# A change to a kernel

A Trainium2 kernel in raw Bass. Each change is traced through the code before it is run; then its result is given, and at the end why.

## The inputs

From the reference program:

~~~python
kernel_name = 'mk_recurrent_d2_jaxref_r4_3d0aa8'
~~~

The reference program's inputs, by name, type and shape:

~~~text
L0_attn_x: float32 [4, 2048, 256]
L0_attn_Ws: float32 [16, 256]
L0_attn_bs: float32 [16]
L0_attn_Wi: float32 [16, 256]
L0_attn_bi: float32 [16]
L0_attn_Wo: float32 [256, 16]
L0_attn_bo: float32 [256]
L0_attn_Wg: float32 [256, 256]
L0_attn_bg: float32 [256]
L0_attn_ln_w: float32 [256]
L0_attn_ln_b: float32 [256]
L0_attn_A: float32 [16, 16]
L0_ffn_Win: float32 [256, 64]
L0_ffn_bin_: float32 [64]
L0_ffn_W1: float32 [64, 16]
L0_ffn_b1: float32 [64, 16]
L0_ffn_W2: float32 [64, 16]
L0_ffn_b2: float32 [64]
L0_ffn_Wout: float32 [64, 256]
L0_ffn_bout: float32 [256]
L1_attn_Wq: float32 [256, 256]
L1_attn_bq: float32 [256]
L1_attn_Wk: float32 [256, 256]
L1_attn_bk: float32 [256]
L1_attn_Wv: float32 [256, 256]
L1_attn_bv: float32 [256]
L1_ffn_wg: float32 [256, 8]
L1_ffn_w1: float32 [8, 256, 1024]
L1_ffn_b1: float32 [8, 1024]
L1_ffn_w2: float32 [8, 1024, 256]
L1_ffn_b2: float32 [8, 256]
~~~

## The kernel

This version passes the check below. Parts that the changes do not touch are left out, as marked.

~~~python
from contextlib import ExitStack
import concourse.bass as bass
from concourse import mybir
P = 128
B, S, D = 4, 2048, 256
KD = D // P
N = B * S
NT = S // P
M, INNER = 64, 16
NR = INNER // 2
NS = 16
GRP = 32
L = 16
SWEEPS = 3
NCH = S // L
CPT = P // L
BANK = 512
H, DK = 16, 16
E, TOPK = 8, 2
HID = 1024
HT = HID // P
CAP = TOPK * N // E
# ... lines 23 to 25 left out
EPS = 1e-5
FIRST = 4
# ... lines 28 to 36 left out
I32 = mybir.dt.int32
# ... lines 38 to 41 left out
AX = mybir.AxisListType
# ... lines 43 to 74 left out
def laid_out(a):
    import numpy as np
    def rows(w):
        return w.reshape(KD, P, -1).transpose(1, 0, 2).reshape(P, -1)
# ... lines 79 to 82 left out
    first = np.zeros((P, W_ALL), np.float32)
# ... lines 84 to 95 left out
    for at, name in ((W_W1, "L0_ffn_W1"), (W_B1, "L0_ffn_b1"), (W_W2, "L0_ffn_W2")):
# ... lines 97 to 101 left out
        first[r, W_BS] = a["L0_attn_bs"]
        first[r, W_BI] = a["L0_attn_bi"]
# ... lines 104 to 114 left out
def program(nc, args):
    v = Shared()
    v.consts, v.x, v.first_w, v.raw_w, v.late_w, v.ew1, v.ew2, v.eb2, v.out = args
    v.xn3_dram = nc.dram_tensor("xn3_rows", [N, D + E], F32, kind="Internal").ap()
    v.y_dram = nc.dram_tensor("expert_sums", [N + CAP, D], F32, kind="Internal").ap()
    stack = ExitStack()
    with stack:
        def sb(name, shape, dt=F32, at=stack):
# ... lines 123 to 129 stand in the diff
        v.iota = v.cst[:, C_IOTA:C_IOTA + P]
        v.prod_st = sb("prod_st", [P, NT, B * D])
        v.x_st = sb("x_st", [P, NT, B * D])
        v.logit_st = sb("logit_st", [P, B, NT, E])
        v.b1t = sb("b1t", [P, (E + 1) * HT])
        v.late_in = v.sem("late_in")
        front = stack.enter_context(ExitStack())
        late = sb("late", [P, L_B1], at=front)
# ... lines 138 to 141 left out
        v.wo_pad = late[:, L_WO:L_WO + B * D].rearrange("p (b d) -> p b d", b=B)
        v.at_blk = late[:, L_AT:L_AT + P]
        v.h_st = sb("h_st", [P, L, NCH], at=front)
        early = stack.enter_context(ExitStack())
        first = sb("first", [P, W_ALL], at=early)
        v.first = first
        v.wu = first[:, W_WU:W_WU + KD * P].rearrange("p (k n) -> p k n", k=KD)
        v.wgate = first[:, W_WG:W_WG + KD * D].rearrange("p (k d) -> p k d", k=KD)
        v.win2 = first[:, W_WIN:W_WIN + KD * P].rearrange("p (k m) -> p k m", k=KD)
        v.woa = first[:, W_WOA:W_WOA + D]
        v.bgate = first[:, W_BG:W_BG + D]
        v.w1c = first[:, W_W1:W_W1 + NR]
        v.u_bias = sb("u_bias", [P, 1], at=early)
        v.bb = sb("bb", [P, NR], at=early)
        v.nbb = sb("nbb", [P, NR], at=early)
        v.dsum = sb("dsum", [P, NR, M], at=early)
        v.gconst = sb("gconst", [P, 1], at=early)
# ... lines 159 to 164 stand in the diff
        early.close()
        attend(nc, v)
        front.close()
        with ExitStack() as back:
            v.idx = sb("idx", [P, E * CAP // P + 2 * BLK], I32, at=back)
            v.dst = sb("dst", [P, E * CAP // P + 2 * BLK], I32, at=back)
            v.raw = sb("raw", [P, 2, KD * HID], at=back)
# ... lines 172 to 176 left out
def prepare(nc, v):
    ident, cst = v.ident, v.cst
    with ExitStack() as c:
        def sb(name, shape, dt=F32):
            return c.enter_context(nc.sbuf_tensor(name, shape, dt))
        def psum(name, shape):
            return c.enter_context(nc.psum_tensor(name, shape, F32))
        sem = v.sem
# ... lines 185 to 195 left out
        first = v.first
# ... lines 197 to 207 left out
        u_done = sem("p_u_done")
        g_done = sem("p_g_done")
        k_done = sem("p_k_done")
        bout_step = sem("p_bout_step")
        with nc.Block() as block:
            @block.sync
            def _(sp):
                sp.dma_start(cst[:, :], v.consts).then_inc(cst_in, 16)
# ... lines 216 to 231 stand in the diff
                pool.memset(v.bout3[:, :], 0.0).then_inc(bout_step, 1)
                pool.wait_ge(raw_in, 16)
                pool.tensor_copy(part3[:, 0, :], bout).then_inc(bout_step, 1)
                for n in range(1, 3):
                    pool.wait_ge(bout_step, 2 * n)
                    pool.tensor_tensor(bout, bout, part3[:, n - 1, :], ALU.subtract).then_inc(bout_step, 1)
# ... lines 238 to 243 left out
            def _(pe):
                pe.wait_ge(first_in, 16)
                pe.wait_ge(lnb_ready, 1)
                for k in range(KD):
                    last = pe.matmul(pg[:, 0:D], lnb_b[:, k, :], v.wgate[:, k, :], start=(k == 0), stop=(k == KD - 1))
                last.then_inc(g_done, 1)
                pe.wait_ge(raw_sum, 1)
                for k in range(KD):
                    last = pe.matmul(pu[:, 0:1], wi[:, k, :], lnb[:, k:k + 1], start=(k == 0), stop=(k == KD - 1))
                last.then_inc(u_done, 1)
                pe.wait_ge(wbs_ready, 1)
                pe.matmul(pk[0:M, 0:1], sel[:, :], wbs[:, :], start=True, stop=True).then_inc(k_done, 1)
            @block.vector
            def _(dve):
                link = sem("p_link")
                done = [0]
                def linked(ins):
                    done[0] += 1
                    ins.then_inc(link, 1)
# ... lines 263 to 270 left out
                dve.tensor_tensor(wi, wi, v.wu, ALU.add).then_inc(raw_sum, 1)
# ... lines 272 to 277 left out
                dve.tensor_reduce(wbs[:, :], wb[:, :], AX.X, ALU.add).then_inc(wbs_ready, 1)
# ... lines 279 to 282 left out
                dve.tensor_tensor(v.bgate, v.bgate, pg[:, 0:D], ALU.add)
                for k in range(KD):
                    dve.tensor_scalar(v.wgate[:, k, :], v.wgate[:, k, :], lnw[:, k:k + 1], None, ALU.mult)
                dve.wait_ge(u_done, 1)
                linked(dve.scalar_tensor_tensor(v.u_bias[:, :], pu[:, 0:1], first[:, W_BS:W_BS + 1],
                                                first[:, W_BI:W_BI + 1], ALU.add, ALU.add))
# ... lines 289 to 303 stand in the diff
            body(i, u, 4)
    for i in (NT // 2 - 2, NT // 2 - 1):
        for u in range(2):
# ... lines 307 to 312 stand in the diff
        def psum(name, shape):
# ... lines 314 to 354 stand in the diff
        low_ready = sem("a_low_ready")
        high_ready = sem("a_high_ready")
        kan_done = sem("a_kan_done")
        gT_ready = sem("a_gT_ready")
# ... lines 359 to 523 stand in the diff
                        pe.wait_ge(high_ready, HALF * t + r + 1)
# ... lines 525 to 598 stand in the diff
                pe.nop()
            @block.scalar
            def _(act):
                def sweep(n):
                    for l in range(L):
# ... lines 604 to 631 stand in the diff
    PAIR0 = [0, 4, 7, 9]
    PV = 2 * B - 1
    with ExitStack() as c:
        def sb(name, shape, dt=F32):
            return c.enter_context(nc.sbuf_tensor(name, shape, dt))
        def psum(name, shape):
            return c.enter_context(nc.psum_tensor(name, shape, F32))
        sem = v.sem
        hs = [sb(f"c_hs{n}", [P, CPT, L]) for n in range(2)]
        xn = [sb(f"c_xn{n}", [P, B, D]) for n in range(2)]
        xnT = sb("c_xnT", [P, KD, BANK])
# ... lines 643 to 651 left out
        st = sb("c_st", [P, B, 6])
        mv = sb("c_mv", [P, B, 2])
        ta = sb("c_ta", [P, B])
        r1 = sb("c_r1", [P, B])
        mhalf = sb("c_mhalf", [P, B])
        eps = sb("c_eps", [P, B])
# ... lines 658 to 661 left out
        pT = psum("c_pT", [P, KD, BANK])
# ... lines 663 to 665 left out
        passed = sem("c_passed")
        open_ = sem("c_open")
# ... lines 668 to 674 left out
        stats = sem("c_stats")
        rchain = sem("c_rchain")
        r_ready = sem("c_r_ready")
        xn_ready = sem("c_xn_ready")
        xn_out = [sem(f"c_xn_out{n}") for n in range(2)]
        t_done = sem("c_t_done")
        t_evac = sem("c_t_evac")
# ... lines 682 to 684 left out
        q_done = sem("c_q_done")
# ... lines 686 to 700 left out
        with nc.Block() as block:
            @block.sync
            def _(sp):
                for s in xn_out:
                    sp.sem_inc(s, 16)
                rows = v.xn3_dram.rearrange("(b t p) d -> t p b d", b=B, p=P)
                with sp.Fori(0, NT // 2) as i:
                    for u in range(2):
                        t = 2 * i + u
                        sp.wait_ge(xn_ready, t + 1)
                        sp.dma_start(rows[t][:, :, 0:D], xn[u][:, :, :]).then_inc(xn_out[u], 16)
                for u in range(2):
                    sp.wait_ge(xn_out[u], 16 * NT // 2 + 16)
                sp.wait_ge(lg_out, 16 * NT)
            @block.gpsimd
            def _(pool):
                pool.sem_inc(pv_step, PV + 1)
                for n, (t, value) in enumerate(((mhalf[:, :], -0.5), (eps[:, :], EPS))):
                    pool.memset(t, value).then_inc(open_, 1)
                    pool.wait_ge(open_, n + 1)
                def scale(t):
                    pool.wait_ge(stats, t + 1)
                    pool.tensor_tensor(ta[:, :], mv[:, :, 1], eps[:, :], ALU.add).then_inc(rchain, 1)
                    pool.wait_ge(rchain, t + 1)
                    pool.tensor_tensor(r1[:, :], ta[:, :], mhalf[:, :], ALU.pow).then_inc(r_ready, 1)
                for t in range(3):
                    scale(t)
                def body(i, u, left):
# ... lines 729 to 731 left out
                    for j in range(B):
# ... lines 733 to 737 left out
                        if n:
                            pool.wait_ge(pv_step, steps_through(t - 1) + n)
                            pool.sem_inc(passed, 1)
# ... lines 741 to 743 left out
                        if j:
                            pool.wait_ge(pv_step, steps_through(t - 1) + n)
                            pool.sem_inc(passed, 1)
                            pool.tensor_tensor(o, o, part, ALU.add).then_inc(pv_step, 1)
# ... lines 748 to 752 left out
            def _(dve):
                dve.memset(sc[:, :, :, :], -1e30).then_inc(masked, 1)
                def layer0(t):
                    dve.wait_ge(o_done, t + 1)
                    dve.tensor_tensor(v.prod_st[:, t, :], pX[:, :, :].rearrange("p b d -> p (b d)"),
                                      v.prod_st[:, t, :], ALU.mult).then_inc(op_ready, 1)
                    dve.wait_ge(op_ready, t + 1)
                    dve.tensor_tensor(v.x_st[:, t, :], v.prod_st[:, t, :], v.x_st[:, t, :], ALU.add).then_inc(x1_ready, 1)
                    dve.wait_ge(x1_ready, t + 1)
                    dve.sem_inc(passed, 1)
# ... lines 763 to 766 left out
                    dve.sem_inc(passed, 1)
                    for b in range(B):
                        last = dve.bn_aggr(mv[:, b, :], st[:, b, :])
                    last.then_inc(stats, 1)
                def normalise(t, u, stores):
                    dve.wait_ge(r_ready, t + 1)
                    dve.wait_ge(xn_out[u], 16 * stores + 16)
                    for b in range(B):
                        last = dve.tensor_scalar(xn[u][:, b, :], v.x_st[:, t, b * D:(b + 1) * D],
                                                 mv[:, b, 0:1], r1[:, b:b + 1], ALU.subtract, ALU.mult)
                    last.then_inc(xn_ready, 1)
# ... lines 778 to 783 left out
                for n in range(1, 3):
                    dve.wait_ge(bias_ready, 2 * n - 1)
                    dve.tensor_tensor(rest[:, :], flat if n == 1 else rest[:, :], part3[:, n - 1, :],
                                      ALU.subtract).then_inc(bias_ready, 1)
# ... lines 788 to 838 left out
            def _(act):
# ... lines 840 to 847 left out
                rows = v.xn3_dram.rearrange("(b t p) d -> t p b d", b=B, p=P)
# ... lines 849 to 889 left out
            def _(pe):
# ... lines 891 to 898 left out
                def turn(t, u):
                    pe.wait_ge(xn_ready, t + 1)
                    for kk in range(KD):
                        for b in range(B):
                            last = pe.transpose(pT[:, kk, b * P:(b + 1) * P], xn[u][:, b, kk * P:(kk + 1) * P], ident)
                    last.then_inc(t_done, 1)
# ... lines 905 to 909 left out
                def body(i, u, left):
                    t = 2 * i + u
                    pe.wait_ge(t_evac, t + 1)
                    for n, (dst, done) in enumerate(((pY, q_done), (pX, k_done), (pY, v_done))):
# ... lines 914 to 928 left out
                        for b in range(B):
                            for kk in range(KD):
                                last = pe.matmul(dst[:, b, :], xnT[:, kk, b * P:(b + 1) * P],
                                                 v.wqkv[:, kk, n * D:(n + 1) * D], start=False, stop=(kk == KD - 1),
                                                 skip_group_check=True)
# ... lines 934 to 940 left out
def route(nc, v):
    K2 = TOPK * NG
    NB = 8
    INNER_N = 4
    with ExitStack() as c:
        def sb(name, shape, dt=F32):
            return c.enter_context(nc.sbuf_tensor(name, shape, dt))
        sem = v.sem
# ... lines 949 to 952 left out
        first = sb("d_first", [P, TOPK, NG])
        total = sb("d_total", [P, E, K2])
        within = sb("d_within", [P, E, K2])
        before = sb("d_before", [P, E, K2])
# ... lines 957 to 959 left out
        slot = sb("d_slot", [P, K2])
# ... lines 961 to 993 left out
        counted = iota[:, :, :].unsqueeze(1).broadcast_to([P, NB // INNER_N, P, INNER_N])
        with nc.Block() as block:
            @block.sync
            def _(sp):
                sp.dma_start(v.raw[:, 0, :].rearrange("p (k h) -> p k h", k=KD),
                             v.ew1[0].rearrange("(k p) h -> p k h", p=P)).then_inc(v.w1_in, 16)
                sp.dma_start(v.raw[:, 1, :].rearrange("p (t d) -> p t d", t=HT),
                             v.ew2[0].rearrange("(t p) d -> p t d", p=P)).then_inc(v.w2_in, 16)
# ... lines 1002 to 1090 left out
        def sb(name, shape, dt=F32):
            return c.enter_context(nc.sbuf_tensor(name, shape, dt))
        def psum(name, shape):
            return c.enter_context(nc.psum_tensor(name, shape, F32))
        sem = v.sem
# ... lines 1096 to 1107 left out
        scale = [sb(f"e_scale{n}", [P, 3], I32) for n in range(2)]
# ... lines 1109 to 1124 left out
        pT = psum("e_pT", [P, KD, BANK])
# ... lines 1126 to 1128 left out
        passed = sem("e_passed")
# ... lines 1130 to 1139 left out
        step = sem("e_step")
        scales_ready = sem("e_scales_ready")
        icols = sem("e_icols")
        x_in = [sem(f"e_x_in{n}") for n in range(2)]
        t_done = sem("e_t_done")
# ... lines 1145 to 1158 left out
        STEPS = 8
# ... lines 1160 to 1389 left out
                def turn(u, uses):
                    pe.wait_ge(x_in[u], 16 * BLK * uses)
                    for k in range(KD):
                        for q in range(BLK):
                            last = pe.transpose(pT[:, k, q * P:(q + 1) * P], xg[u][:, q, k * P:(k + 1) * P], v.ident)
                    last.then_inc(t_done, 1)
# ... lines 1396 to 1445 left out
def combine(nc, v):
    with ExitStack() as c:
        def sb(name, shape, dt=F32):
            return c.enter_context(nc.sbuf_tensor(name, shape, dt))
        sem = v.sem
        NB = 8
# ... lines 1452 to 1454 left out
        passed = sem("f_passed")
# ... lines 1456 to 1476 left out
                def body(i, n, left):
                    t = NB * i + n
                    sp.wait_ge(o_ready, t + 1)
                    sp.dma_start(dst[t], ya[n][:, :].rearrange("p (b d) -> p b d", b=B)).then_inc(o_out[n], 16)
                    if left >= AHEAD:
                        m = (n + AHEAD) % NB
                        sp.wait_ge(o_out[m], 16 * (i + (n + AHEAD) // NB) + 16)
                        load(t + AHEAD, m)
# ... lines 1485 to 1488 left out
            def _(act):
                def body(i, n, left):
                    act.wait_ge(y_in[n], 16 * (i + 1))
                    act.sem_inc(passed, 1)
                    act.activation(ya[n][:, :], ya[n][:, :], ACT.Silu).then_inc(silu_ready, 1)
                rounds(act, body)
            @block.vector
            def _(dve):
                def body(i, n, left):
                    t = NB * i + n
                    dve.wait_ge(silu_ready, t + 1)
                    dve.tensor_tensor(ya[n][:, :], ya[n][:, :], v.prod_st[:, t, :], ALU.mult).then_inc(sg_ready, 1)
                rounds(dve, body)
            @block.gpsimd
            def _(pool):
                def body(i, n, left):
                    t = NB * i + n
                    pool.wait_ge(sg_ready, t + 1)
                    pool.sem_inc(passed, 1)
                    pool.tensor_tensor(ya[n][:, :], ya[n][:, :], v.x_st[:, t, :], ALU.add).then_inc(o_ready, 1)
                rounds(pool, body)
# ... lines 1510 to 1515 left out
    first, raw, late = laid_out(host)
# ... lines 1517 to 1525 left out
~~~

## The check

Each version is built for the chip and then run in the instruction-level simulator with its race detector on. The run must end, and the outputs must be finite and agree with the reference within bounds. A version can fail by a data race, a semaphore race, a deadlock, NaN or inf, wrong values, a read of memory that it has not written, or a refusal by the build. The simulator fills memory that was never written with NaN and refuses most reads of bytes that still belong to an earlier tile.

## Change 1, to the kernel above

~~~diff
--- before.py
+++ after.py
@@ -123,7 +123,7 @@
             return at.enter_context(nc.sbuf_tensor(name, shape, dt))
         v.sem = lambda name: stack.enter_context(nc.semaphore(name))
         v.x_first = v.sem("x_first")
-        v.x_in = v.sem("x_in")
+        v.x_in = [v.sem(f"x_in{n}") for n in range(NT // FIRST - 1)]
         v.cst = sb("cst", [P, C_ALL])
         v.ident = v.cst[:, C_ID:C_ID + P]
         v.ones = v.cst[:, C_ONE:C_ONE + P]
@@ -159,6 +159,8 @@
         v.bout3 = sb("bout3", [P, D], BF16, at=early)
         v.one3 = sb("one3", [P, P], BF16, at=early)
         v.u_st = sb("u_st", [P, L, NCH], at=early)
+        v.flag = sb("flag", [1, 1], I32, at=early)
+        v.state, v.summed, v.flagged = v.sem("r_state"), v.sem("r_summed"), v.sem("r_flagged")
         prepare(nc, v)
         mix(nc, v)
         recur(nc, v)
@@ -216,16 +218,17 @@
                 for b in range(B):
                     sp.dma_start(v.x_st[:, 0:FIRST, b * D:(b + 1) * D],
                                  v.x[b, 0:FIRST * P, :].rearrange("(t p) d -> p t d", p=P)).then_inc(v.x_first, 16)
+                for n in range(1, NT // FIRST):
+                    for b in range(B):
+                        rows = v.x[b, n * FIRST * P:(n + 1) * FIRST * P, :]
+                        sp.dma_start(v.x_st[:, n * FIRST:(n + 1) * FIRST, b * D:(b + 1) * D],
+                                     rows.rearrange("(t p) d -> p t d", p=P)).then_inc(v.x_in[n - 1], 16)
                 sp.dma_start(v.late[:, :], v.late_w[:, 0:L_B1]).then_inc(v.late_in, 16)
                 sp.dma_start(v.b1t[:, :], v.late_w[:, L_B1:L_ALL]).then_inc(v.late_in, 16)
             @block.scalar
             def _(act):
                 act.dma_start(first[:, :], v.first_w).then_inc(first_in, 16)
                 act.dma_start(raw[:, :], v.raw_w).then_inc(raw_in, 16)
-                act.wait_ge(v.x_first, 16 * B)
-                for b in range(B):
-                    act.dma_start(v.x_st[:, FIRST:, b * D:(b + 1) * D],
-                                  v.x[b, FIRST * P:, :].rearrange("(t p) d -> p t d", p=P)).then_inc(v.x_in, 16)
             @block.gpsimd
             def _(pool):
                 pool.memset(v.one3[:, :], 1.0)
@@ -289,15 +292,6 @@
                 linked(dve.tensor_tensor(v.u_bias[:, :], v.u_bias[:, :], cst[:, C_SAT:C_SAT + 1], ALU.add))
                 dve.wait_ge(k_done, 1)
                 linked(dve.tensor_tensor(v.gconst[0:M, :], pk[0:M, 0:1], first[0:M, W_B2:W_B2 + 1], ALU.add))
-def pairs(eng, body, first=0):
-    for i in range(first):
-        for u in range(2):
-            body(i, u, True, True)
-    with eng.Fori(first, NT // 2 - 1) as i:
-        for u in range(2):
-            body(i, u, True, True)
-    for u in range(2):
-        body(NT // 2 - 1, u, u == 0, False)
 def tiles(eng, body):
     with eng.Fori(0, NT // 2 - 2) as i:
         for u in range(2):
@@ -307,6 +301,7 @@
             body(i, u, NT - 1 - 2 * i - u)
 def mix(nc, v):
     ident = v.ident
+    SLOTS = 4
     with ExitStack() as c:
         def sb(name, shape, dt=F32):
             return c.enter_context(nc.sbuf_tensor(name, shape, dt))
@@ -314,41 +309,55 @@
             return c.enter_context(nc.psum_tensor(name, shape, F32))
         sem = v.sem
         HALF = NR // 2
+        PAIR = 2
         xn = [sb(f"a_xn{n}", [P, B, D]) for n in range(2)]
-        xnT = sb("a_xnT", [P, KD, BANK])
         low = [sb(f"a_low{n}", [P, BANK]) for n in range(HALF)]
         s2 = sb("a_s2", [P, BANK])
         ag = sb("a_ag", [P, P])
         high = [*(sb(f"a_high{n}", [P, BANK]) for n in range(HALF - 1)), s2]
         gT = sb("a_gT", [P, BANK])
         sf = sb("a_sf", [P, B * D])
-        st = sb("a_st", [P, B, 6])
-        mv = sb("a_mv", [P, B, 2])
-        r1 = sb("a_r1", [P, B])
-        again = [sb(f"a_again{n}", [P, B]) for n in range(2)]
-        ta = sb("a_ta", [P, B])
-        mhalf = sb("a_mhalf", [P, B])
-        eps = sb("a_eps", [P, B])
+        st = [sb(f"a_st{n}", [P, B, 6]) for n in range(2)]
+        mv = sb("a_mv", [P, NT, B, 2])
+        r1 = sb("a_r1", [P, NT, B])
+        nmr = sb("a_nmr", [P, NT, B])
+        again = sb("a_again", [P, NT, B])
+        ta = sb("a_ta", [P, PAIR, B])
+        tb = sb("a_tb", [P, PAIR, B])
+        mhalf = sb("a_mhalf", [P, PAIR, B])
+        mone = sb("a_mone", [P, PAIR, B])
+        eps = sb("a_eps", [P, PAIR, B])
+        zero = sb("a_zero", [P, D])
+        ends = sb("r_ends", [P, NCH])
+        diff = sb("r_diff", [P, NCH])
+        differs = sb("r_differs", [P, 1])
         pT = psum("a_pT", [P, KD, BANK])
         pS = psum("a_pS", [P, BANK])
         pGU = psum("a_pGU", [P, BANK])
         pG = psum("a_pG", [P, B, D])
         pZ = psum("a_pZ", [P, B, D])
+        turned = [pT[:, :, :].rearrange("p k c -> p (k c)"), pG[:, :, :].rearrange("p b d -> p (b d)")]
+        pU = [pS, pGU]
+        pR = [pT[:, n, 0:NCH] for n in range(2)]
         passed = sem("a_passed")
         open_ = sem("a_open")
+        cleared = sem("a_cleared")
+        zeroed = sem("a_zeroed")
         bn = sem("a_bn")
         stats = sem("a_stats")
         rchain = sem("a_rchain")
         r_ready = sem("a_r_ready")
+        nmr_ready = sem("a_nmr_ready")
+        first_xn = sem("a_first_xn")
         xn_ready = sem("a_xn_ready")
         again_ready = sem("a_again_ready")
         t_done = sem("a_t_done")
         t_evac = sem("a_t_evac")
+        u_done = sem("a_u_done")
+        ag_ready = sem("a_ag_ready")
+        u_evac = sem("a_u_evac")
         s_done = sem("a_s_done")
         s2_ready = sem("a_s2_ready")
-        u_done = sem("a_u_done")
-        u_evac = sem("a_u_evac")
-        ag_ready = sem("a_ag_ready")
         g_done = sem("a_g_done")
         y_ready = sem("a_y_ready")
         thy_ready = sem("a_thy_ready")
@@ -359,165 +368,261 @@
         z_done = sem("a_z_done")
         sf_ready = sem("a_sf_ready")
         p_done = sem("a_p_done")
+        again_xn = sem("a_again_xn")
         xs_ready = sem("a_xs_ready")
-        q_done = sem("a_q_done")
+        x_done = sem("a_x_done")
+        halved = sem("a_halved")
+        saved = sem("r_saved")
+        compared = sem("r_compared")
+        counted = sem("r_counted")
+        state, summed, flagged = v.state, v.summed, v.flagged
+        def xnT(t):
+            return v.prod_st[:, t, :].rearrange("p (k c) -> p k c", k=KD)
+        def steps_at(t, slot):
+            j = SLOTS * t + slot
+            return [(j, j // L, j % L)] if j < SWEEPS * L else []
         with nc.Block() as block:
             @block.sync
             def _(sp):
-                sp.wait_ge(v.late_in, 32)
+                sp.wait_ge(cleared, 1)
+                sp.wait_ge(t_evac, NT)
+                parts = (N + CAP) // (P * 8)
+                for n in range(parts):
+                    rows = slice(n * P * 8, (n + 1) * P * 8)
+                    sp.dma_start(v.y_dram[rows, :].rearrange("(p r) d -> p r d", p=P),
+                                 zero[:, :].unsqueeze(1).broadcast_to([P, 8, D])).then_inc(zeroed, 16)
+                sp.wait_ge(zeroed, 16 * parts)
             @block.gpsimd
             def _(pool):
-                for n, (t, value) in enumerate(((mhalf[:, :], -0.5), (eps[:, :], EPS))):
-                    pool.memset(t, value).then_inc(open_, 1)
+                for n, (t, value) in enumerate(((mhalf, -0.5), (mone, -1.0), (eps, EPS))):
+                    pool.memset(t[:, :, :], value).then_inc(open_, 1)
                     pool.wait_ge(open_, n + 1)
-                def scales(t, u):
-                    pool.wait_ge(stats, t + 1)
-                    pool.tensor_tensor(ta[:, :], mv[:, :, 1], eps[:, :], ALU.add).then_inc(rchain, 1)
-                    pool.wait_ge(rchain, 4 * t + 1)
-                    pool.tensor_tensor(r1[:, :], ta[:, :], mhalf[:, :], ALU.pow).then_inc(r_ready, 1)
-                    pool.wait_ge(r_ready, t + 1)
-                    pool.tensor_tensor(ta[:, :], mv[:, :, 1], r1[:, :], ALU.mult).then_inc(rchain, 1)
-                    pool.wait_ge(rchain, 4 * t + 2)
-                    pool.tensor_tensor(ta[:, :], ta[:, :], r1[:, :], ALU.mult).then_inc(rchain, 1)
-                    pool.wait_ge(rchain, 4 * t + 3)
-                    pool.tensor_tensor(ta[:, :], ta[:, :], eps[:, :], ALU.add).then_inc(rchain, 1)
-                    pool.wait_ge(rchain, 4 * t + 4)
-                    pool.tensor_tensor(again[u][:, :], ta[:, :], mhalf[:, :], ALU.pow).then_inc(again_ready, 1)
-                scales(0, 0)
-                def body(i, u, more, two_more):
-                    if more:
-                        scales(2 * i + u + 1, 1 - u)
-                pairs(pool, body)
+                for k in range(NT // PAIR):
+                    ts = slice(PAIR * k, PAIR * k + PAIR)
+                    pool.wait_ge(stats, PAIR * (k + 1))
+                    pool.tensor_tensor(ta[:, :, :], mv[:, ts, :, 1], eps[:, :, :], ALU.add).then_inc(rchain, 1)
+                    pool.tensor_tensor(tb[:, :, :], mv[:, ts, :, 0], mone[:, :, :], ALU.mult).then_inc(rchain, 1)
+                    pool.wait_ge(rchain, 5 * k + 2)
+                    pool.tensor_tensor(r1[:, ts, :], ta[:, :, :], mhalf[:, :, :], ALU.pow).then_inc(r_ready, 1)
+                    pool.wait_ge(r_ready, k + 1)
+                    pool.tensor_tensor(nmr[:, ts, :], tb[:, :, :], r1[:, ts, :], ALU.mult).then_inc(nmr_ready, 1)
+                    pool.tensor_tensor(ta[:, :, :], mv[:, ts, :, 1], r1[:, ts, :], ALU.mult).then_inc(rchain, 1)
+                    pool.wait_ge(rchain, 5 * k + 3)
+                    pool.wait_ge(nmr_ready, k + 1)
+                    pool.tensor_tensor(ta[:, :, :], ta[:, :, :], r1[:, ts, :], ALU.mult).then_inc(rchain, 1)
+                    pool.wait_ge(rchain, 5 * k + 4)
+                    pool.tensor_tensor(ta[:, :, :], ta[:, :, :], eps[:, :, :], ALU.add).then_inc(rchain, 1)
+                    pool.wait_ge(rchain, 5 * k + 5)
+                    pool.tensor_tensor(again[:, ts, :], ta[:, :, :], mhalf[:, :, :], ALU.pow).then_inc(again_ready, 1)
+                    pool.wait_ge(again_ready, k + 1)
+                pool.memset(zero[:, :], 0.0).then_inc(cleared, 1)
             @block.vector
             def _(dve):
-                for s in (p_done, y_ready):
-                    dve.sem_inc(s, 1)
-                def measure(t, reused=True):
+                def measure(t):
+                    if t == 0:
+                        dve.wait_ge(v.x_first, 16 * B)
+                    elif t % FIRST == 0:
+                        dve.wait_ge(v.x_in[t // FIRST - 1], 16 * B)
                     for b in range(B):
-                        last = dve.bn_stats(st[:, b, :], v.x_st[:, t, b * D:(b + 1) * D])
+                        last = dve.bn_stats(st[t % 2][:, b, :], v.x_st[:, t, b * D:(b + 1) * D])
                     last.then_inc(bn, 1)
                     dve.wait_ge(bn, t + 1)
-                    if reused:
-                        dve.wait_ge(again_ready, t)
-                    dve.sem_inc(passed, 1)
                     for b in range(B):
-                        last = dve.bn_aggr(mv[:, b, :], st[:, b, :])
+                        last = dve.bn_aggr(mv[:, t, b, :], st[t % 2][:, b, :])
                     last.then_inc(stats, 1)
-                def normalise(t, u, reused=True):
-                    dve.wait_ge(r_ready, t + 1)
-                    if reused:
-                        dve.wait_ge(q_done, t - 1)
+                def first_rows(t):
+                    dve.wait_ge(r_ready, t // PAIR + 1)
+                    if t >= 2:
+                        dve.wait_ge(t_done, t - 1)
+                    dve.tensor_scalar(xn[t % 2][:, 0, :], v.x_st[:, t, 0:D], mv[:, t, 0, 0:1], r1[:, t, 0:1],
+                                      ALU.subtract, ALU.mult).then_inc(first_xn, 1)
+                def take_u(t):
+                    src = pU[t % 2]
+                    dve.wait_ge(u_done, t + 1)
+                    if t:
+                        dve.wait_ge(u_evac, t)
+                    dve.tensor_copy(ag[:, :], src[:, P:2 * P]).then_inc(ag_ready, 1)
+                    dve.wait_ge(ag_ready, t + 1)
+                    dve.tensor_tensor(v.u_st[:, :, t * CPT:(t + 1) * CPT].rearrange("p l c -> p c l"),
+                                      src[:, 0:P].rearrange("p (c l) -> p c l", l=L),
+                                      ag[:, :].rearrange("p (c l) -> p c l", l=L), ALU.mult).then_inc(u_evac, 1)
+                for t in range(PAIR):
+                    measure(t)
+                for t in range(NT):
+                    if t + PAIR < NT:
+                        measure(t + PAIR)
+                    first_rows(t)
+                    if t:
+                        take_u(t - 1)
+                take_u(NT - 1)
+                def normalise(t):
                     for b in range(B):
-                        last = dve.tensor_scalar(xn[u][:, b, :], v.x_st[:, t, b * D:(b + 1) * D],
-                                                 mv[:, b, 0:1], r1[:, b:b + 1], ALU.subtract, ALU.mult)
-                    last.then_inc(xn_ready, 1)
-                def finish(t, u):
-                    dve.wait_ge(sf_ready, t + 1 + 1)
-                    xf = xn[u][:, :, :].rearrange("p b d -> p (b d)")
-                    dve.tensor_tensor(xf, xf, sf[:, :], ALU.mult).then_inc(xs_ready, 1)
-                    dve.wait_ge(thy_ready, t + 1)
-                    dve.sem_inc(passed, 1)
-                    dve.scalar_tensor_tensor(v.prod_st[:, t, :], v.prod_st[:, t, :], 1.0,
-                                             sf[:, :], ALU.add, ALU.mult).then_inc(p_done, 1)
-                    dve.wait_ge(xs_ready, t + 1)
-                    dve.sem_inc(passed, 1)
-                    dve.tensor_tensor(v.x_st[:, t, :], v.x_st[:, t, :], xf, ALU.add).then_inc(q_done, 1)
-                dve.wait_ge(v.x_first, 16 * B)
-                measure(0, reused=False)
-                normalise(0, 0, reused=False)
-                def body(i, u, more, two_more):
-                    t = 2 * i + u
-                    first = isinstance(i, int) and t == 0
-                    if isinstance(i, int) and t + 1 == FIRST:
-                        dve.wait_ge(v.x_in, 16 * B)
-                    if more:
-                        measure(t + 1)
+                        last = dve.tensor_scalar(xn[t % 2][:, b, :], v.x_st[:, t, b * D:(b + 1) * D],
+                                                 mv[:, t, b, 0:1], r1[:, t, b:b + 1], ALU.subtract, ALU.mult)
+                    last.then_inc(again_xn, 1)
+                def units(t):
                     dve.wait_ge(s2_ready, t + 1)
                     for n in range(HALF):
                         r = HALF + n
                         dve.tensor_scalar(high[n][:, :], s2[:, :], v.w1c[:, r:r + 1], v.nbb[:, r:r + 1],
                                           ALU.mult, ALU.max).then_inc(high_ready, 1)
-                    dve.wait_ge(u_done, t + 1)
-                    dve.tensor_copy(ag[:, :], pGU[:, P:2 * P]).then_inc(ag_ready, 1)
-                    dve.wait_ge(ag_ready, t + 1)
-                    dve.tensor_tensor(v.u_st[:, :, bass.ts(t, CPT)].rearrange("p l c -> p c l"),
-                                      pGU[:, 0:P].rearrange("p (c l) -> p c l", l=L),
-                                      ag[:, :].rearrange("p (c l) -> p c l", l=L), ALU.mult).then_inc(u_evac, 1)
-                    if not first:
-                        finish(t - 1, 1 - u)
-                    if more:
-                        normalise(t + 1, 1 - u, reused=not first)
+                def finish(t):
+                    xf = xn[t % 2][:, :, :].rearrange("p b d -> p (b d)")
+                    dve.wait_ge(sf_ready, t + 1)
+                    dve.wait_ge(again_xn, t + 1)
+                    dve.tensor_tensor(xf, xf, sf[:, :], ALU.mult).then_inc(xs_ready, 1)
+                    dve.wait_ge(thy_ready, t + 1)
+                    dve.scalar_tensor_tensor(v.prod_st[:, t, :], v.prod_st[:, t, :], 1.0,
+                                             sf[:, :], ALU.add, ALU.mult).then_inc(p_done, 1)
+                    dve.wait_ge(xs_ready, t + 1)
+                    dve.tensor_tensor(v.x_st[:, t, :], v.x_st[:, t, :], xf, ALU.add).then_inc(x_done, 1)
+                dve.wait_ge(t_done, NT)
+                normalise(0)
+                units(0)
+                for t in range(NT):
                     dve.wait_ge(g_done, t + 1)
-                    dve.sem_inc(passed, 1)
                     for b in range(B):
                         last = dve.scalar_tensor_tensor(v.prod_st[:, t, b * D:(b + 1) * D], pG[:, b, :],
-                                                        again[u][:, b:b + 1], v.bgate, ALU.mult, ALU.add)
+                                                        again[:, t, b:b + 1], v.bgate, ALU.mult, ALU.add)
                     last.then_inc(y_ready, 1)
-                pairs(dve, body, first=FIRST // 2)
-                finish(NT - 1, 1)
+                    if t:
+                        finish(t - 1)
+                    if t + 1 < NT:
+                        if t:
+                            dve.wait_ge(x_done, t)
+                        normalise(t + 1)
+                        units(t + 1)
+                    if t == 2:
+                        dve.wait_ge(v.late_in, 32)
+                        dve.tensor_scalar(v.wo_pad, v.wo_pad, 0.5, None, ALU.mult).then_inc(halved, 1)
+                    elif t == 9:
+                        dve.wait_ge(state, L * (SWEEPS - 1))
+                        dve.tensor_copy(ends[:, :], v.h_st[:, L - 1, :]).then_inc(saved, 1)
+                    elif t == 13:
+                        dve.wait_ge(saved, 1)
+                        dve.wait_ge(state, L * SWEEPS)
+                        dve.tensor_tensor(diff[:, :], v.h_st[:, L - 1, :], ends[:, :], ALU.not_equal).then_inc(compared, 1)
+                        dve.wait_ge(compared, 1)
+                        dve.tensor_reduce(differs[:, :], diff[:, :], AX.X, ALU.max).then_inc(compared, 1)
+                    elif t == NT - 1:
+                        dve.wait_ge(counted, 1)
+                        dve.tensor_copy(v.flag[0:1, 0:1], pT[0:1, 0, 0:1]).then_inc(flagged, 1)
+                finish(NT - 1)
             @block.scalar
             def _(act):
                 act.preload_act_table_set("silu_and_others")
-                for s in (gT_ready, sf_ready):
-                    act.sem_inc(s, 1)
-                def evac(t):
+                def rows(t):
+                    act.wait_ge(nmr_ready, t // PAIR + 1)
+                    if t >= 2:
+                        act.wait_ge(t_done, t - 1)
+                    for b in range(1, B):
+                        last = act.activation(xn[t % 2][:, b, :], v.x_st[:, t, b * D:(b + 1) * D], ACT.Identity,
+                                              scale=r1[:, t, b:b + 1], bias=nmr[:, t, b:b + 1])
+                    last.then_inc(xn_ready, 1)
+                def take_turned(t):
                     act.wait_ge(t_done, t + 1)
-                    act.activation(xnT[:, :, :], pT[:, :, :], ACT.Copy).then_inc(t_evac, 1)
-                evac(0)
-                def body(i, u, more, two_more):
-                    t = 2 * i + u
+                    act.activation(v.prod_st[:, t, :], turned[t % 2], ACT.Copy).then_inc(t_evac, 1)
+                for t in range(NT):
+                    rows(t)
+                    if t:
+                        take_turned(t - 1)
+                take_turned(NT - 1)
+                def take_s(t):
                     act.wait_ge(s_done, t + 1)
-                    act.sem_inc(passed, 1)
                     act.activation(s2[:, :], pS[:, :], ACT.Copy).then_inc(s2_ready, 1)
+                def units(t):
                     for r in range(HALF):
                         act.activation(low[r][:, :], pS[:, :], ACT.Relu, bias=v.bb[:, r:r + 1],
                                        scale=v.w1c[:, r:r + 1]).then_inc(low_ready, 1)
+                def step(t, slot):
+                    for j, n, l in steps_at(t, slot):
+                        act.wait_ge(summed, j + 1)
+                        if j == SWEEPS * L - 1:
+                            act.wait_ge(saved, 1)
+                        act.activation(v.h_st[:, l, :], pR[j % 2], ACT.Tanh, bias=v.u_bias[:, 0:1]).then_inc(state, 1)
+                take_s(0)
+                units(0)
+                for t in range(NT):
+                    step(t, 0)
+                    act.wait_ge(y_ready, t + 1)
+                    act.activation(v.prod_st[:, t, :], v.prod_st[:, t, :], ACT.Tanh, scale=0.5).then_inc(thy_ready, 1)
                     act.wait_ge(kan_done, t + 1)
+                    act.activation(gT[:, :], pGU[:, :], ACT.Identity, bias=v.gconst[:, 0:1]).then_inc(gT_ready, 1)
+                    step(t, 1)
+                    if t + 1 < NT:
+                        take_s(t + 1)
+                    step(t, 2)
+                    if t + 1 < NT:
+                        units(t + 1)
                     act.wait_ge(z_done, t + 1)
-                    act.activation(gT[:, :], pGU[:, :], ACT.Identity, bias=v.gconst[:, 0:1]).then_inc(gT_ready, 1)
-                    if more:
-                        evac(t + 1)
-                    act.wait_ge(y_ready, t + 1 + 1)
-                    act.sem_inc(passed, 1)
-                    act.activation(v.prod_st[:, t, :], v.prod_st[:, t, :], ACT.Tanh, scale=0.5).then_inc(thy_ready, 1)
-                    act.wait_ge(z_done, t + 1 + 1)
-                    act.wait_ge(p_done, t + 1)
+                    if t:
+                        act.wait_ge(p_done, t)
                     act.activation(sf[:, :], pZ[:, :, :].rearrange("p b d -> p (b d)"), ACT.Silu).then_inc(sf_ready, 1)
-                pairs(act, body)
+                    step(t, 3)
             @block.tensor
             def _(pe):
-                pe.sem_inc(z_done, 1)
-                def turn(t, u):
+                def turn(t):
+                    dst = turned[t % 2]
+                    pe.wait_ge(first_xn, t + 1)
                     pe.wait_ge(xn_ready, t + 1)
+                    if t >= 2:
+                        pe.wait_ge(t_evac, t - 1)
                     for k in range(KD):
                         for b in range(B):
-                            last = pe.transpose(pT[:, k, b * P:(b + 1) * P], xn[u][:, b, k * P:(k + 1) * P], ident)
+                            at = k * BANK + b * P
+                            last = pe.transpose(dst[:, at:at + P], xn[t % 2][:, b, k * P:(k + 1) * P], ident)
                     last.then_inc(t_done, 1)
-                turn(0, 0)
-                def body(i, u, more, two_more):
-                    t = 2 * i + u
+                def recurrence_input(t):
+                    dst = pU[t % 2]
                     pe.wait_ge(t_evac, t + 1)
-                    for k in range(KD):
-                        last = pe.matmul(pS[:, :], v.win2[:, k, :], xnT[:, k, :], start=(k == 0), stop=(k == KD - 1))
-                    last.then_inc(s_done, 1)
-                    pe.wait_ge(gT_ready, t + 1)
-                    pe.wait_ge(again_ready, t + 1)
+                    pe.wait_ge(again_ready, t // PAIR + 1)
+                    if t >= 2:
+                        pe.wait_ge(u_evac, t - 1)
                     for b in range(B):
-                        pe.matmul(pGU[GRP * b:GRP * b + GRP, P:2 * P], again[u][:, b:b + 1].broadcast_to([P, GRP]), ident,
+                        pe.matmul(dst[GRP * b:GRP * b + GRP, P:2 * P], again[:, t, b:b + 1].broadcast_to([P, GRP]), ident,
                                   start=True, stop=True)
                     for k in range(KD):
                         for b in range(B):
                             r = slice(GRP * b, GRP * b + GRP)
-                            last = pe.matmul(pGU[r, 0:P], v.wu[:, k, r], xnT[:, k, b * P:(b + 1) * P],
+                            last = pe.matmul(dst[r, 0:P], v.wu[:, k, r], xnT(t)[:, k, b * P:(b + 1) * P],
                                              start=(k == 0), stop=(k == KD - 1))
                     last.then_inc(u_done, 1)
-                    pe.wait_ge(y_ready, t + 1)
+                for t in range(NT):
+                    turn(t)
+                    if t:
+                        recurrence_input(t - 1)
+                recurrence_input(NT - 1)
+                def inner(t):
+                    for k in range(KD):
+                        last = pe.matmul(pS[:, :], v.win2[:, k, :], xnT(t)[:, k, :], start=(k == 0), stop=(k == KD - 1))
+                    last.then_inc(s_done, 1)
+                def step(t, slot):
+                    for j, n, l in steps_at(t, slot):
+                        if j:
+                            pe.wait_ge(state, j)
+                        ins = pe.matmul(pR[j % 2], ident, v.u_st[:, l, :], start=True, stop=(j == 0),
+                                        skip_group_check=True)
+                        if l:
+                            ins = pe.matmul(pR[j % 2], v.at_blk, v.h_st[:, l - 1, :], start=False, stop=True,
+                                            skip_group_check=True)
+                        elif n:
+                            ins = pe.matmul(pR[j % 2][:, 1:NCH], v.at_blk, v.h_st[:, L - 1, 0:NCH - 1],
+                                            start=False, stop=True, skip_group_check=True)
+                        ins.then_inc(summed, 1)
+                pe.wait_ge(u_evac, NT)
+                pe.wait_ge(v.late_in, 32)
+                inner(0)
+                for t in range(NT):
+                    if t:
+                        pe.wait_ge(y_ready, t)
                     for b in range(B):
                         for k in range(KD):
-                            last = pe.matmul(pG[:, b, :], xnT[:, k, b * P:(b + 1) * P], v.wgate[:, k, :],
+                            last = pe.matmul(pG[:, b, :], xnT(t)[:, k, b * P:(b + 1) * P], v.wgate[:, k, :],
                                              start=(k == 0), stop=(k == KD - 1))
                     last.then_inc(g_done, 1)
-                    pe.wait_ge(u_evac, t + 1)
+                    step(t, 0)
+                    if t:
+                        pe.wait_ge(gT_ready, t)
                     for r in range(HALF):
                         pe.wait_ge(low_ready, HALF * t + r + 1)
                         pe.matmul(pGU[0:M, :], v.dsum[:, r, :], low[r][:, :], start=(r == 0), stop=(r == HALF - 1))
@@ -525,74 +630,48 @@
                         last = pe.matmul(pGU[M:2 * M, :], v.dsum[:, HALF + r, :], high[r][:, :],
                                          start=(r == 0), stop=(r == HALF - 1))
                     last.then_inc(kan_done, 1)
-                    if more:
-                        turn(t + 1, 1 - u)
-                    pe.wait_ge(sf_ready, t + 1)
+                    step(t, 1)
+                    if t + 1 < NT:
+                        inner(t + 1)
+                    step(t, 2)
+                    if t:
+                        pe.wait_ge(sf_ready, t)
                     for n in range(2):
                         pe.matmul(pZ[:, 2 * n:2 * n + 2, :], v.one3[:, :],
                                   v.bout3[:, :].unsqueeze(1).broadcast_to([P, 2, D]),
                                   start=True, stop=False, skip_group_check=True)
-                    pe.wait_ge(gT_ready, t + 1 + 1)
+                    pe.wait_ge(gT_ready, t + 1)
                     for b in range(B):
                         last = pe.matmul(pZ[:, b, :], gT[:, b * P:(b + 1) * P], v.woa, start=False, stop=True,
                                          skip_group_check=True)
                     last.then_inc(z_done, 1)
-                pairs(pe, body)
+                    step(t, 3)
+                    if t == NT - 2:
+                        pe.wait_ge(compared, 2)
+                        pe.matmul(pT[0:1, 0, 0:1], differs[:, :], v.ones[:, 0:1], start=True, stop=True).then_inc(counted, 1)
 def recur(nc, v):
     with ExitStack() as c:
-        sem = v.sem
-        ends = c.enter_context(nc.sbuf_tensor("r_ends", [P, NCH], F32))
-        diff = c.enter_context(nc.sbuf_tensor("r_diff", [P, NCH], F32))
-        differs = c.enter_context(nc.sbuf_tensor("r_differs", [P, 1], F32))
-        flag = c.enter_context(nc.sbuf_tensor("r_flag", [1, 1], I32))
         pr = c.enter_context(nc.psum_tensor("r_p", [P, L, NCH], F32))
-        pf = c.enter_context(nc.psum_tensor("r_pf", [P, BANK], F32))
         STEPS = BANK // NCH
-        summed = sem("r_summed")
-        state = sem("r_state")
-        saved = sem("r_saved")
-        compared = sem("r_compared")
-        counted = sem("r_counted")
-        flagged = sem("r_flagged")
-        zero = c.enter_context(nc.sbuf_tensor("r_zero", [P, 8 * D], F32))
-        cleared = sem("r_cleared")
-        zeroed = sem("r_zeroed")
+        state, summed, flagged = v.state, v.summed, v.flagged
         with nc.Block() as block:
-            @block.gpsimd
-            def _(pool):
-                pool.memset(zero[:, :], 0.0).then_inc(cleared, 1)
-            @block.sync
-            def _(sp):
-                sp.wait_ge(cleared, 1)
-                parts = (N + CAP) // (P * 8)
-                for n in range(parts):
-                    rows = slice(n * P * 8, (n + 1) * P * 8)
-                    sp.dma_start(v.y_dram[rows, :].rearrange("(p r) d -> p (r d)", p=P), zero[:, :]).then_inc(zeroed, 16)
-                sp.wait_ge(zeroed, 16 * parts)
             @block.tensor
             def _(pe):
-                def sweep(n, first=False):
+                def sweep(n):
                     pe.wait_ge(state, L * n)
                     for q in range(L // STEPS):
-                        ins = pe.matmul(pr[:, q * STEPS:(q + 1) * STEPS, :].rearrange("p l c -> p (l c)"), v.ident,
-                                        v.u_st[:, q * STEPS:(q + 1) * STEPS, :].rearrange("p l c -> p (l c)"),
-                                        start=True, stop=False, skip_group_check=True)
-                        if q == 0 and first:
-                            ins.then_inc(summed, 1)
-                        elif q == 0:
+                        pe.matmul(pr[:, q * STEPS:(q + 1) * STEPS, :].rearrange("p l c -> p (l c)"), v.ident,
+                                  v.u_st[:, q * STEPS:(q + 1) * STEPS, :].rearrange("p l c -> p (l c)"),
+                                  start=True, stop=False, skip_group_check=True)
+                        if q == 0:
                             pe.matmul(pr[:, 0, 1:NCH], v.at_blk, v.h_st[:, L - 1, 0:NCH - 1],
                                       start=False, stop=True, skip_group_check=True).then_inc(summed, 1)
                     for l in range(1, L):
                         pe.wait_ge(state, L * n + l)
                         pe.matmul(pr[:, l, :], v.at_blk, v.h_st[:, l - 1, :],
                                   start=False, stop=True, skip_group_check=True).then_inc(summed, 1)
-                sweep(0, first=True)
-                for n in range(1, SWEEPS):
-                    sweep(n)
-                pe.wait_ge(compared, 2)
-                pe.matmul(pf[0:1, 0:1], differs[:, :], v.ones[:, 0:1], start=True, stop=True).then_inc(counted, 1)
                 pe.wait_ge(flagged, 1)
-                again = pe.value_load(flag[0:1, 0:1], min_val=0, max_val=P)
+                again = pe.value_load(v.flag[0:1, 0:1], min_val=0, max_val=P)
                 with pe.If(again > 0):
                     with pe.Fori(SWEEPS, NCH + 1) as n:
                         sweep(n)
@@ -604,28 +683,12 @@
                         act.wait_ge(summed, L * n + l + 1)
                         act.activation(v.h_st[:, l, :], pr[:, l, :], ACT.Tanh,
                                        bias=v.u_bias[:, 0:1]).then_inc(state, 1)
-                for n in range(SWEEPS - 1):
-                    sweep(n)
-                act.wait_ge(saved, 1)
-                sweep(SWEEPS - 1)
                 act.wait_ge(flagged, 1)
-                again = act.value_load(flag[0:1, 0:1], min_val=0, max_val=P)
+                again = act.value_load(v.flag[0:1, 0:1], min_val=0, max_val=P)
                 with act.If(again > 0):
                     with act.Fori(SWEEPS, NCH + 1) as n:
                         sweep(n)
                 act.nop()
-            @block.vector
-            def _(dve):
-                dve.tensor_scalar(v.wo_pad, v.wo_pad, 0.5, None, ALU.mult)
-                dve.wait_ge(state, L * (SWEEPS - 1))
-                dve.tensor_copy(ends[:, :], v.h_st[:, L - 1, :]).then_inc(saved, 1)
-                dve.wait_ge(saved, 1)
-                dve.wait_ge(state, L * SWEEPS)
-                dve.tensor_tensor(diff[:, :], v.h_st[:, L - 1, :], ends[:, :], ALU.not_equal).then_inc(compared, 1)
-                dve.wait_ge(compared, 1)
-                dve.tensor_reduce(differs[:, :], diff[:, :], AX.X, ALU.max).then_inc(compared, 1)
-                dve.wait_ge(counted, 1)
-                dve.tensor_copy(flag[0:1, 0:1], pf[0:1, 0:1]).then_inc(flagged, 1)
 def attend(nc, v):
     ident = v.ident
     NP = B * (B + 1) // 2
~~~

### Trace

1. Inventory in diff order.
   - `x_in` becomes three semaphores.
   - `flag` and `r_state`, `r_summed`, `r_flagged` move up to `program`.
   - `prepare`: the remaining x loads move from ScalarE's queue to sync's, four tiles per group.
   - `pairs` is removed.
   - `mix`: `xnT` now lives in `prod_st`. `st` has two copies. `mv`, `r1`, `nmr`, `again` are per tile. `zero`, `ends`, `diff`, `differs` arrive. `turned` = pT/pG, `pU` = pS/pGU, `pR` = the two pT banks.
   - The y_dram clear moves to `mix`. Every engine runs a first loop (transpose, u) and a second loop (gate, KAN, output) with 48 recurrence steps interleaved.
   - `recur` keeps only the conditional sweeps.

2. x loads. Groups n=1..3 cover tiles 4..7, 8..11, 12..15 and increment `v.x_in[n - 1]` by 64 in all. `measure(t)` waits at t=0 on `x_first` 64, and at 4, 8, 12 on `x_in[0..2]` 64. ScalarE's `rows(t)` has no DMA wait, but `nmr_ready` comes from Pool after `stats`, which comes from the waiting `measure`. Each semaphore serves one group and is waited in full. Closed.

3. Space. `xnT` gave back 4096 bytes and the old small tiles 224. The new ones are mv 512, r1/nmr/again 768, five pair tiles 160, st 192, zero 1024, ends and diff 1024, differs 4: 3684. The scope shrinks, even with `flag`. PSUM is 2+1+1+2+2 = 8 banks, unchanged.

4. Pool chain. Per k, `rchain` gains 2 (ta, tb), then 1, 1, 1: five, matching 5k+2, +3, +4, +5. Is `tb` overwritten at k+1 before `nmr` reads it? `nmr_ready` k+1 is waited inside k. Is `ta` overwritten before `again` reads it? `again_ready` k+1 is waited at the end. r1's readers follow `r_ready`. All operands are SBUF, legal for Pool.

5. First loop, transposes. `turn(0)` writes pT, `turn(1)` pG, `turn(2)` waits `t_evac` 1, so tile 0 has left pT; `turn(15)` waits 14, so tile 13 has left pG. Offset k*512+b*128 keeps each transpose inside a bank. xn rows: row 0 from VectorE, rows 1..3 from ScalarE, both waiting `t_done` t-1 for tile t-2. The transpose waits both `first_xn` and `xn_ready`. The layout k*512+b*128 matches `xnT(t)`, 1024 floats.

6. First loop, u. Even tiles use pS, odd pGU. `recurrence_input(2)` waits `u_evac` 1, tile 0's read. PE writes one bank while VectorE reads the other. Within a bank, the `again` matmul is complete before the `wu` groups start, and the four `wu` groups lie in separate quadrants; the Trainium skill's PSUM page makes those independent. `ag` is rewritten only after `u_evac` t.

7. Does the first loop lock? At t=5 VectorE measures 7, writes row 0 after `t_done` 4, then needs `u_done` 5, from `recurrence_input(4)`, issued after `turn(5)`. `turn(5)` needs ScalarE `rows(5)`, issued after `take_turned(3)`; `recurrence_input(4)` needs `take_turned(4)`, which follows `rows(5)`. It also needs `u_evac` 3, from iteration 3. The tail call supplies tile 15. No cycle.

8. Handover. PE waits `u_evac` 16 before `inner(0)` writes pS, and earlier `t_evac` 16, so pT and pG are free for pR and gates. VectorE's `normalise(0)` waits `t_done` 16, covering all earlier transposes of xn. It reads `again` later, ordered through `u_done`, since PE waited `again_ready`.

9. prod_st reuse. The gate result overwrites `xnT(t)` after `g_done` t+1. `inner(t)` and `recurrence_input(t)` precede that gate on PE, and the Trainium skill's TensorE page says matmuls complete in program order. Gate t+1 waits `y_ready` t+1 before rewriting pG.

10. s2 is both a source and `high[3]`. Can `take_s(t + 1)` overwrite it early? ScalarE waits `kan_done` t+1 first, and kan t waited `high_ready` 4t+4, after VectorE's four reads. The same chain frees low and high. `inner(t + 1)` overwrites pS after kan t waited `low_ready` 4t+4, so ScalarE's reads ended. gT is rewritten at t+1 after `z_done` t+1; pGU is rewritten after `gT_ready` t; pZ after `sf_ready` t.

11. xn and sf: `normalise(t + 1)` reuses the parity of t-1 and waits `x_done` t, which is `finish(t - 1)`. sf t waits `p_done` t; the earlier multiply by sf precedes it on VectorE's strict FIFO.

12. Recurrence. j = 4t+slot runs 0..47 over t=0..11. Step j waits `state` j, so bank j%2, last read at j-2, is free and `h_st[l-1]` is written. j=0: u alone, with stop true. j=16: u plus columns 1..127 from `h_st[15]`. j=47: ScalarE waits `saved` before replacing `h_st[15]`; `ends` was taken after state 32, and no step 32..46 writes row 15. The comparison waits state 48. `at_blk` follows `late_in` 32. Each start clears only its own bank, with no other group open there.

13. Does the second loop lock? At t, PE goes gate, step0, kan, step1, inner, step2, pZ, step3; ScalarE goes step0, tanh, gT, step1, take_s, step2, units, sf, step3. Both list the steps in matching order. VectorE issues y before `finish(t - 1)`, so `y_ready` t+1 never waits on sf t. `units(t + 1)` needs `s2_ready` t+2 from ScalarE's iteration t, whose needs before it include y and kan. At t=7 state reaches 32, before VectorE's wait at 9. `saved` precedes `y_ready` 11, so step 47 proceeds. VectorE at 13 gives `compared` 2, PE at 14 gives `counted`, VectorE at 15 consumes it after `finish(14)`. No cycle.

14. Flag and fallback: pT bank 0 is idle after state 48, which the comparison waited for. `recur` waits `flagged` 1; counts continue at 48 for n=3, giving `summed` 49 for l=0. Both sequencers read `v.flag`, alive until `early.close()`.

15. y_dram clear: (8192+2048)/1024 = 10 DMAs, source a step-0 repeat, `zero` set before `cleared`, 160 waited in full. `wo_pad` is halved once, after `late_in` 32, and its old halving is gone. nmr = -mean*r1 gives the same rows as subtract-then-multiply, up to rounding.

16. Forecast: no fault found. The riskiest new access is the recurrence step in pT and `h_st`, interleaved with the tile pipeline: `t_evac` 16 hands pT over, `pe.wait_ge(state, j)` orders step against step, and ScalarE's wait on `saved` protects the copy into `ends`. Residual doubt lies in unseen lines and in build rules for the new access patterns.

Verdict before the run: it passes the check (chance of passing: 84 in 100).

### Result

The version passed the check. It also gave the right result on a Trainium2 chip.

## Why change 1 passed

A near version failed with a semaphore race:

~~~text
SemaphoreRace: DVE (I-355) waits for semaphore $101 x_in >= 64, which can be met by SP (I-57) (incremented it to 16), SP (I-58) (incremented it to 32), SP (I-59) (incremented it to 48), SP (I-60) (incremented it to 64) and also by SP (I-65) (incremented it to 144), SP (I-66) (incremented it to 160), SP (I-67) (incremented it to 176), SP (I-68) (incremented it to 192): on hardware the wait may pass after either.
~~~

From that version to this one:

~~~diff
--- before.py
+++ after.py
@@ -124,5 +124,5 @@
         v.sem = lambda name: stack.enter_context(nc.semaphore(name))
         v.x_first = v.sem("x_first")
-        v.x_in = v.sem("x_in")
+        v.x_in = [v.sem(f"x_in{n}") for n in range(NT // FIRST - 1)]
         v.cst = sb("cst", [P, C_ALL])
         v.ident = v.cst[:, C_ID:C_ID + P]
@@ -223,5 +223,5 @@
                         rows = v.x[b, n * FIRST * P:(n + 1) * FIRST * P, :]
                         sp.dma_start(v.x_st[:, n * FIRST:(n + 1) * FIRST, b * D:(b + 1) * D],
-                                     rows.rearrange("(t p) d -> p t d", p=P)).then_inc(v.x_in, 16)
+                                     rows.rearrange("(t p) d -> p t d", p=P)).then_inc(v.x_in[n - 1], 16)
                 sp.dma_start(v.late[:, :], v.late_w[:, 0:L_B1]).then_inc(v.late_in, 16)
                 sp.dma_start(v.b1t[:, :], v.late_w[:, L_B1:L_ALL]).then_inc(v.late_in, 16)
@@ -423,5 +423,5 @@
                         dve.wait_ge(v.x_first, 16 * B)
                     elif t % FIRST == 0:
-                        dve.wait_ge(v.x_in, 16 * B * (t // FIRST))
+                        dve.wait_ge(v.x_in[t // FIRST - 1], 16 * B)
                     for b in range(B):
                         last = dve.bn_stats(st[t % 2][:, b, :], v.x_st[:, t, b * D:(b + 1) * D])
~~~

The place where this version could most easily have broken is the split load of x. Three groups of four DMAs, `n` = 1 to 3, are all queued on sync with no wait between them, and `measure` must read tiles 4, 8 and 12 only after the matching group has landed.

What keeps it right is one semaphore per group: `.then_inc(v.x_in[n - 1], 16)` against `dve.wait_ge(v.x_in[t // FIRST - 1], 16 * B)`. Each semaphore receives exactly four increments of 16, and the wait asks for all 64, so no other DMA can meet it.

The near version counted all twelve DMAs on a single `x_in`. Its message says that the wait for 64 could be met by I-57 to I-60, and also by I-65 to I-68, which are likely the third group. The rule stands in the message and on the Trainium skill's DMA page: DMAs in flight together finish in no fixed order, and a shared semaphore can reach its count through a later DMA's completions. `bn_stats` could then read rows of `x_st` that had not landed.

ScalarE's `rows` has no DMA wait of its own. It is covered through `stats` and `nmr_ready`.

The trace in hindsight. The forecast was right. Step 2 decided it: "Each semaphore serves one group and is waited in full". Step 3 holds on a recount. Old `st` 96, `mv` 32, and six tiles of 16 (`r1`, two `again`, `ta`, `mhalf`, `eps`) give 96, in all 224, and the new sum 512+768+160+192+1024+1024+4 is 3684. Step 1 is false in "Every engine runs a first loop (transpose, u) and a second loop": only PE, ScalarE and VectorE do. Pool runs one loop of scales, sync only clears `y_dram`, and the 48 recurrence steps are interleaved on PE and ScalarE alone. The later steps do not rest on that sentence. The doubt in step 16 about build rules for the new access patterns is settled for this program by the pass; the chip result was right as well.

To carry over. When one load is split into several DMA groups that are in flight together and waited for separately, check that each group has its own semaphore and that the wait asks for that group's full count.
